# A change to a kernel

A Trainium2 kernel in raw Bass. Each change is traced through the code before it is run; then its result is given, and at the end why.

## The inputs

The reference program's inputs, by name, type and shape:

~~~text
x: float32 [8, 256, 256]
ctx_1024: float32 [8, 120, 256]
mask_1x1xSxS2_ik0: int32 [1, 1, 256, 120]
L0_xattn_w_q: float32 [256, 256]
L0_xattn_w_k: float32 [256, 256]
L0_xattn_w_v: float32 [256, 256]
L0_xattn_w_o: float32 [256, 256]
L0_ffn_gate_w: float32 [256, 64]
L0_ffn_shared_gate_w: float32 [256, 1]
L0_ffn_shared_gate_up_w: float32 [256, 1024]
L0_ffn_shared_down_w: float32 [512, 256]
L0_ffn_expert_gate_up_w: float32 [64, 256, 256]
L0_ffn_expert_down_w: float32 [64, 128, 256]
L1_xattn_W_q: float32 [256, 256]
L1_xattn_b_q: float32 [256]
L1_xattn_W_k: float32 [256, 256]
L1_xattn_b_k: float32 [256]
L1_xattn_W_v: float32 [256, 256]
L1_xattn_b_v: float32 [256]
L1_xattn_W_o: float32 [256, 256]
L1_xattn_b_o: float32 [256]
L1_ffn_gate_weight: float32 [32, 256]
L1_ffn_gate_bias: float32 [32]
L1_ffn_w_gate: float32 [32, 256, 128]
L1_ffn_w_up: float32 [32, 256, 128]
L1_ffn_w_down: float32 [32, 128, 256]
L1_ffn_shared_w_gate: float32 [256, 128]
L1_ffn_shared_w_up: float32 [256, 128]
L1_ffn_shared_w_down: float32 [128, 256]
L1_ffn_anchor_w_gate: float32 [16, 256, 64]
L1_ffn_anchor_w_up: float32 [16, 256, 64]
L1_ffn_anchor_w_down: float32 [16, 64, 256]
~~~

## The kernel

This version passes the check below. Parts that the changes do not touch are left out, as marked.

~~~python
import numpy as np
import concourse.bass as bass
from concourse import mybir
from contextlib import ExitStack
F32 = mybir.dt.float32
I32 = mybir.dt.int32
U32 = mybir.dt.uint32
ALU = mybir.AluOpType
ACT = mybir.ActivationFunctionType
AX = mybir.AxisListType
P = 128
D = 256
# ... lines 13 to 16 left out
ROW = 280
E0 = 64
CAP = 128
R1 = 32
NA = 16
E1 = R1 + NA
T1 = 127
TA = 31
# ... lines 25 to 31 left out
NB1 = 8
# ... lines 33 to 36 left out
DUM = R1 * SEG
# ... lines 38 to 43 left out
NTL = T1 + TA
# ... lines 45 to 48 left out
def constants():
# ... lines 50 to 53 left out
    parts = [
# ... lines 55 to 63 left out
        ("nb1", np.broadcast_to(BIG1 - P * (SEG * j + (j >= R1))[:, :E1], (P, E1))),
        ("part", p),
        ("pad", np.full((P, 8), NEG)),
# ... lines 67 to 75 left out
ORDER = list(range(NTL))
# ... lines 77 to 85 left out
    def __init__(self, engine, sems):
        self.engine, self.sems, self.had = engine, sems, {}
    def wait_ge(self, name, n):
        if n > self.had.get(name, 0):
            self.engine.wait_ge(self.sems[name], n)
            self.had[name] = n
class Chain:
    def __init__(self, sem):
        self.sem, self.n = sem, 0
    def up(self):
        self.n += 1
        return self.sem, 1
WNAMES = ["wq0", "wk0", "wv0", "wo0", "wq1", "wk1", "wv1", "wo1"]
SIGNALS = (
    ["l_c", "l_ct", "l_mask", "l_wr0", "l_s0", "l_sd", "l_small", "out"]
    + [f"l_x{i}" for i in range(4)] + ["l_" + n for n in WNAMES]
# ... lines 102 to 108 stand in the diff
    + ["a_own", "a_kt", "a_ln", "a_ht", "a_q", "a_ex", "a_pt", "a_rc", "a_ln2", "a_h2t", "a_d", "a_sig", "a_ew", "a_sco"]
    + ["a_ss", "a_sl", "a_gu", "a_yt", "a_fin"]
    + ["dv", "d_ln", "d_h", "d_v", "d_cap", "d_mx", "d_pt", "d_cx", "d_x", "d_ln2", "d_hr", "d_lg", "d_sn", "d_sel", "d_ps"]
    + ["d_sum", "d_ri", "d_as", "d_add", "d_xt", "d_wc", "d_di", "d_ac", "d_kt", "d_bq", "d_xc", "d_tot", "d_pad", "d_cnt"]
    + ["d_tab", "d_xf", "d_out", "d_md", "d_m", "d_yt", "rx7"]
)
def build(nc, a, out):
    place = constants()[1]
    ncst = sum(n for _, n in place.values())
    buf0 = nc.dram_tensor("buf0", [E0 * P, ROW], F32)
    buf1 = nc.dram_tensor("buf1", [(DUM_A + 1) * P, ROW], F32)
    yb0 = nc.dram_tensor("yb0", [(2048 + P) * Q, D], F32)
    yb1 = nc.dram_tensor("yb1", [2048 * 6, D], F32)
    yba = nc.dram_tensor("yba", [2048, D], F32)
    x_d = a["x"].rearrange("b s d -> (b s) d").rearrange("(n p) d -> p n d", p=P)
    out_d = out.rearrange("b s d -> (b s) d").rearrange("(n p) d -> p n d", p=P)
    with ExitStack() as ctx:
        def sb(name, shape, dt=F32):
            return ctx.enter_context(nc.sbuf_tensor(name, shape, dt))
        PS = ctx.enter_context(nc.psum_tensor("PS", [P, 8, 512], F32))
        C = sb("C", [P, ncst])
        def cst(name):
            o, n = place[name]
            return C[:, o:o + n]
        ident, upper, ones = cst("ident"), cst("upper"), cst("ones")
        X = sb("X", [P, NT, D])
        H2T = sb("H2T", [P, 2, NT * P])
# ... lines 136 to 142 stand in the diff
        WC = sb("WC", [P, 8])
        DI = sb("DI", [P, NTL], I32)
        TE = sb("TE", [P, NTL])
        TI = sb("TI", [P, NTL], I32)
        JK = sb("JK", [P, 2, 2, 8])
        SS_ = sb("SS_", [P, 2, 512])
        AS_ = sb("AS_", [P, 4, 512])
        BO = sb("BO", [P, D])
        BQK = sb("BQK", [P, 4])
        GB = sb("GB", [P, R1])
        WR1 = sb("WR1", [P, 2, R1])
        SIG = sb("SIG", [P, NT])
        ST = sb("ST", [P, 4, 2, 6])
        MV = sb("MV", [P, 4, 2, 2])
        NW = sb("NW", [P, 4, 2, 2])
        MX = sb("MX", [P, 3, 8])
# ... lines 159 to 173 left out
        TU = sb("TU", [P, NTL], I32)
# ... lines 175 to 212 left out
        BV = reg(D)
        RP = reg(256).rearrange("p (s e) -> p s e", s=4)
        SEL = reg(256).rearrange("p (s e) -> p s e", s=4)
        EQ = reg(12 * R1).rearrange("p (s n) -> p s n", s=2)
# ... lines 217 to 227 left out
        YTS = [YT[:, i, :] for i in range(3)] + [AS_[:, 3, 0:D], AS_[:, 3, D:2 * D], AS_[:, 2, D:2 * D]]
        YTS0 = YTS[0:3] + [R[:, NR - 3 * ROW - D * i:NR - 3 * ROW - D * (i - 1)] for i in (3, 2, 1)]
        SG0L = R[:, late:late + 2048].rearrange("p (c n) -> p c n", c=2)
        SD0L = R[:, late + 2048:late + 3072].rearrange("p (c n) -> p c n", c=4)
        SD0B = BX[:, :, :].rearrange("p s n -> p (s n)")[:, 0:1024].rearrange("p (c n) -> p c n", c=4)
        W1 = R[:, 0:24576].rearrange("p (e n) -> p e n", e=R1)
        WA = R[:, 24576:28672].rearrange("p (l n) -> p l n", l=NA)
        WD = R[:, 28672:32768].rearrange("p (l n) -> p l n", l=NA)
        YF = R[:, 0:NT * 1536].rearrange("p (s n) -> p s n", s=NT)
        YA = R[:, 24576:24576 + NT * D].rearrange("p (s n) -> p s n", s=NT)
        CM3 = SG0R[:, 0:E1 * 16].rearrange("p (e j) -> p e j", j=16)
        PADF = SG0R[:, E1 * 16:E1 * 17]
        h2f = H2T[:, :, :].rearrange("p c n -> p (c n)")
        RX = h2f[:, 0:NB1 * ROW].rearrange("p (s n) -> p s n", s=NB1)
        MEQ = h2f[:, 2304:2304 + 8 * BATCH].rearrange("p (j k) -> p j k", k=8)
# ... lines 243 to 248 stand in the diff
        sd1 = WS1[:, 512:768]
        yv0 = yb0.rearrange("(t k) d -> t (k d)", k=Q)
        yv1 = yb1.rearrange("(t k) d -> t (k d)", k=6)
        yv1p = yv1.rearrange("(n p) m -> p n m", p=P)
        yva = yba.rearrange("(n p) d -> p n d", p=P)
        buf1t = buf1.rearrange("(u p) r -> u p r", p=P)
        S = {name: ctx.enter_context(nc.semaphore(name)) for name in SIGNALS}
        def chunks(name):
            return a[name].rearrange("(c p) n -> p c n", p=P)
        def aw(l, i):
            return (AW1 if l else AW0)[:, i, :, :]
        def key_bank(l, c, half):
            return 2 * c + half if l else ((2, 3), (4, 6))[c][half]
        def ps_scores(l, u, half):
            return PS[:, (2 * u + half) % 3 if l else half, :].rearrange("p (h k) -> p h k", k=P)[:, :, 0:SK]
# ... lines 264 to 268 left out
        def two(ap):
            return ap.rearrange("p (c t) -> p c t", c=2)
        def mm(e, out_, pairs):
            for i, (left, right) in enumerate(pairs):
                m = e.matmul(out_, left, right, start=(i == 0), stop=(i == len(pairs) - 1))
            return m
        def tr2(e, out_, src):
            e.transpose(out_[:, 0:128], src[:, 0:128], ident)
            return e.transpose(out_[:, 128:256], src[:, 128:256], ident)
# ... lines 278 to 282 left out
                if next(g, "end") == "end":
                    active.remove(g)
        def result(i):
            j = i - E0
            s = i % NYT if j < 0 else j % NYT
            return s, i // NYT + 1 if j < 0 else (E0 - s + NYT - 1) // NYT + j // NYT + 1
        def all_back(w, i):
            for k in range(i - NYT + 1, i + 1):
                s, n = result(k)
                w.wait_ge(f"yt{s}", 16 * n)
        def routed(i):
            return ORDER[i] < T1
        def landed(i):
            s = i % NB1
            return arrival(s), 16 * (i // NB1 + 1 + (len(range(s, E0, NBX)) if s < NBX else 0))
# ... lines 298 to 304 stand in the diff
            return MS[:, j // BATCH % 2, j % BATCH, 1:2]
        class Numbers:
            def __init__(self, engine, table, routed_most, anchor_most):
                self.engine, self.table, self.most, self.had = engine, table, (routed_most, anchor_most), {}
            def of(self, i):
                o = ORDER[i]
                kind, first, size = (0, 0, T1) if o < T1 else (1, T1, TA)
                b = (o - first) // 4
                if (kind, b) not in self.had:
                    at = first + 4 * b
                    self.had.pop((kind, b - 2), None)
                    self.had[kind, b] = nc.values_load_multi_w_load_instructions(
                        self.table[0:1, at:min(at + 4, first + size)], engines=[self.engine], min_val=0,
                        max_val=self.most[kind], skip_runtime_bounds_check_because="the table holds minima with this bound",
                        bass_reorder=False)[1]
                return self.had[kind, b][(o - first) % 4]
        def width(i):
            return P if ORDER[i] < T1 else 64
# ... lines 323 to 352 left out
        def _(e):
            w = Once(e, S)
            def attention(l, behind, ready):
# ... lines 356 to 368 left out
                if l:
                    w.wait_ge("d_xt", E0)
                    w.wait_ge("d_ac", E0)
# ... lines 372 to 376 left out
                def keys_out(c, halves=(0, 1)):
                    for half in halves:
                        mm(e, PS[:, key_bank(l, c, half), 0:480],
                           [(wk[:, k, c * P:c * P + P], CT[:, k, half * 480:half * 480 + 480]) for k in range(2)]).then_inc(
                               S["s_kt"], 1)
                def values_out(b):
                    w.wait_ge(f"l_{WNAMES[4 * l + 2]}", 16)
                    m = bank("v", b, sem="d_v", n=8 * l + b + 1)
                    mm(e, m[0:SK, :], [(CT[:, k, b * SK:b * SK + SK], wv[:, k, :]) for k in range(2)]).then_inc(S["s_v"], 1)
                def rows_in(b, i):
                    w.wait_ge("l_c", 16)
                    w.wait_ge("d_h", 16 * l + 2 * b + i + 1)
                    tr2(e, bank("ht", 2 * b + i, sem="a_ht", n=16 * l + 2 * b + i + 1), HH[:, b % 2, i, :]).then_inc(S["s_tr"], 1)
                def queries(b, c):
# ... lines 391 to 393 left out
                    mm(e, m, [(wq[:, k, c * P:c * P + P], HT[:, b % 2, k, :]) for k in range(2)]).then_inc(S["s_q"], 1)
# ... lines 395 to 405 left out
                def scores(u):
# ... lines 407 to 414 left out
                    for c in range(2):
                        for half in range(2):
                            r = slice(64 * half, 64 * half + 64)
# ... lines 418 to 457 left out
                def finish(n, active):
# ... lines 459 to 467 left out
                    mm(e, bank("wo", n, sem="d_x", n=16 * l + n + 1), pairs).then_inc(S["s_wo"], 1)
                    yield from pause(11)
                    w.wait_ge("d_hr", 16 * l + n + 1)
                    tr2(e, bank("h2t", n, sem="a_h2t", n=16 * l + n + 1), HR[:, n % 6, 0:D]).then_inc(S["s_h2t"], 1)
                    yield from pause(3)
                    w.wait_ge("a_h2t", 16 * l + n + 1)
                    if l == 0:
                        w.wait_ge("l_wr0", 16)
                        m = bank("rt", n, sem="d_lg", n=n + 1)
                        mm(e, m[:, 0:65], [(H2T[:, i, n * P:n * P + P], WR0[:, i, :]) for i in range(2)]).then_inc(S["s_rt"], 1)
                        yield from pause(6)
                    else:
                        w.wait_ge("l_small", 128)
                        m = bank("rt", n, sem="a_sco", n=n + 1)
                        mm(e, m[:, 0:R1], [(H2T[:, i, n * P:n * P + P], WR1[:, i, :]) for i in range(2)]).then_inc(S["s_rt"], 1)
                        yield from pause(14)
                    wd = E1 if l else 64
# ... lines 485 to 492 left out
                    mm(e, m[:, 0:wd], [(upper, SEL[:, s, 0:wd]), (ones, SUM[:, k, 0:wd])]).then_inc(S["s_ps"], 1)
# ... lines 494 to 531 left out
                def last_downs():
                    yield from pause(18)
                    for j in range(4):
                        n = 4 * BESIDE + j
                        w.wait_ge("l_sd", 16)
                        mm(e, bank("dn", n, sem="d_add", n=n + 1),
                           [(AS_[:, i, j * P:j * P + P], SD0B[:, i, :]) for i in range(4)]).then_inc(S["s_dn"], 1)
                        yield from pause(6)
                def tables():
# ... lines 541 to 544 left out
                    mm(e, m[:, 0:E1], [(ones, SUM[:, 0, 0:E1])]).then_inc(S["s_tot"], 1)
# ... lines 546 to 549 left out
                    for o, col in ((0, 3), (NTL, 2)):
                        e.matmul(m[:, o:o + T1], CNT[:, col:col + 1].broadcast_to([P, P]), ident[:, 0:T1], start=True, stop=True)
                        x = e.matmul(m[:, o + T1:o + NTL], CNT[:, col + 4:col + 5].broadcast_to([P, P]), ident[:, 0:TA],
# ... lines 553 to 555 left out
            def shared(l, nchunk, gate, up, down, ready, groups):
                k = nchunk * groups[0]
                for g in groups:
# ... lines 559 to 573 left out
                    for i in range(nchunk):
                        if k > 1:
# ... lines 576 to 580 left out
                            mm(e, PS[:, 2 * ws, :], [(gate(c, i), rhs[c]) for c in range(2)])
                            mm(e, PS[:, 2 * ws + 1, :], [(up(c, i), rhs[c]) for c in range(2)]).then_inc(S["s_gu"], 1)
                        k += 1
                        yield from pause(6)
                    for j in range(4):
# ... lines 586 to 589 left out
                        mm(e, PS[:, bk, 0:256],
# ... lines 591 to 611 left out
            def turn_rows(i):
                j = i if i < E0 else i - E0
                w.wait_ge(f"bx{i % NBX}", 16 * (i // NBX + 1))
                if j > 1:
                    w.wait_ge("d_xt", i - 1)
                tr2(e, PS[:, j % 2, 0:256], BXS[i % NBX][:, 0:D]).then_inc(S["s_ta"], 1)
# ... lines 618 to 621 left out
            def shared_step(what, k):
                if what == "down":
# ... lines 624 to 627 left out
                    mm(e, PS[:, 6 + j % 2, 0:256],
# ... lines 629 to 634 left out
                if what == "gate":
                    w.wait_ge("a_ss", k)
                    mm(e, PS[:, 6, :], [(SG0L[:, c, i * P:i * P + P], rhs[c]) for c in range(2)])
                else:
                    w.wait_ge("d_as", k)
                    mm(e, PS[:, 7, :], [(SG0L[:, c, 512 + i * P:512 + i * P + P], rhs[c]) for c in range(2)]).then_inc(
                        S["s_gu"], 1)
            w.wait_ge("a_h2t", 16)
            for i in range(-FRONT, E0 + 3):
# ... lines 644 to 648 left out
                if 0 <= i - 1 < E0:
                    j = i - 1
                    s = j % NEW
                    w.wait_ge("d_xt", j + 1)
                    w.wait_ge(f"ew{s // 2}", 32 * (j // NEW + 1))
                    if j > 1:
                        w.wait_ge("d_ac", j - 1)
                    for o in range(2):
                        x = mm(e, PS[:, 2 + j % 2, o * P:o * P + P],
                               [(EWR[s][:, k * 256 + o * P:k * 256 + o * P + P], XT[:, j % 3, k, :]) for k in range(2)])
                    x.then_inc(S["s_g"], 1)
                if 0 <= i - 3 < E0:
                    j = i - 3
                    w.wait_ge("d_ac", j + 1)
                    if j > 1:
                        w.wait_ge("a_yt", j - 1)
                    e.matmul(PS[:, 4 + j % 2, 0:256], AC[:, j % 3, :], EWR[j % NEW][:, 512:768], start=True, stop=True).then_inc(
                        S["s_y"], 1)
            w.wait_ge("d_xt", E0)
            w.wait_ge("d_ac", E0)
            w.wait_ge("a_yt", E0)
            for i in range(4):
                k, rhs = 4 * BESIDE + i, [H2T[:, c, BESIDE * 512:BESIDE * 512 + 512] for c in range(2)]
                w.wait_ge("d_as", k - 1)
                mm(e, PS[:, 2 * (k % 2), :], [(SG0L[:, c, i * P:i * P + P], rhs[c]) for c in range(2)])
                mm(e, PS[:, 2 * (k % 2) + 1, :], [(SG0L[:, c, 512 + i * P:512 + i * P + P], rhs[c]) for c in range(2)]).then_inc(
                    S["s_gu"], 1)
            def shared_behind():
                def half(g, weights):
# ... lines 678 to 684 left out
                    return mm(e, PS[:, 2 * (g % 2) + (weights is su1), :],
# ... lines 686 to 705 left out
                half(2, su1).then_inc(S["s_gu"], 1)
                yield from pause(5)
                downs(1)
                yield
                half(3, sg1)
                yield from pause(3)
                half(3, su1).then_inc(S["s_gu"], 1)
                yield from pause(4)
                downs(2)
                yield
                downs(3)
            ready1 = set()
            attention(1, [shared_behind()], ready1)
            w.wait_ge("d_tab", 1)
            w.wait_ge("d_add", 32)
            w.wait_ge("d_as", 20)
# ... lines 722 to 746 stand in the diff
                    if not routed(j):
                        w.wait_ge("p_at", 1)
                    left, src = (AC, W1[:, bass.ds(regs[j], 1), 512:768]) if routed(j) else (ACA, WD[:, bass.ds(regs[j], 1), :])
                    e.matmul(PS[:, 4 + j % 2, 0:256], left[:, j % 3, :], src.rearrange("p a n -> p (a n)"),
                             start=True, stop=True).then_inc(S["s_y"], 1)
            w.wait_ge("d_xt", E0 + NTL)
            w.wait_ge("d_ac", E0 + NTL)
            w.wait_ge(*scaled1(NTL - 2))
            w.wait_ge(*scaled1(NTL - 1))
            for at, n in enumerate(SUMMED):
                e.matmul(PS[:, at, 0:256], ident, X[:, n, :], start=True, stop=False)
            for at, n in enumerate(SUMMED):
                w.wait_ge(f"w1_{n // 2}", 32)
                for k in range(6):
                    e.matmul(PS[:, at, 0:256], ident, YF[:, n, k * D:k * D + D], start=False, stop=False)
            for at, n in enumerate(SUMMED):
                w.wait_ge(f"ya{n // 4}", 16)
                e.matmul(PS[:, at, 0:256], ident, YA[:, n, :], start=False, stop=True).then_inc(S["s_fin"], 1)
        @block.sync
        def _(e):
            w = Once(e, S)
            def clears():
                w.wait_ge("p_z", 1)
                b0f = buf0.rearrange("a b -> (a b)").rearrange("(p r n) -> p r n", p=P, n=ROW)
                y0f = yb0.rearrange("a b -> (a b)").rearrange("(p r n) -> p r n", p=P, n=D)
                for r in range(0, 64, 8):
                    e.dma_start(b0f[:, r:r + 8, :], Z[:, :].unsqueeze(1).broadcast_to([P, 8, ROW])).then_inc(S["z_b0"], 16)
                for k in range(17):
                    w.wait_ge("s_s", 2 * k + 2)
                    rs = slice(4 * k, 4 * k + 4)
                    e.dma_start(y0f[:, rs, :], Z[:, 0:D].unsqueeze(1).broadcast_to([P, 4, D])).then_inc(S["z_y0"], 16)
# ... lines 778 to 802 left out
            def w1_load(g):
                es = slice(4 * g, 4 * g + 4)
                e.dma_start(W1[:, es, :], a["w1"][:, es, :]).then_inc(S[f"w1_{g}"], 16)
# ... lines 806 to 819 left out
            def bx0_load(i):
                if i >= NBX:
                    w.wait_ge("s_ta", i - NBX + 1)
# ... lines 823 to 842 left out
            w.wait_ge("s_ta", E0)
# ... lines 844 to 869 left out
            def pad(x):
                w.wait_ge("d_pad", 1)
                r = e.value_load(PAD[0:1, x:x + 1], min_val=0, max_val=DUM_A * P)
                e.dma_start(buf1[bass.ds(r, P), :], Z[:, :]).then_inc(S["pad_s"], 16)
            for x in range(8):
                pad(x)
            def bx1_load(i):
                w.wait_ge("d_tab", 1)
                r = e.value_load(TU[0:1, ORDER[i]:ORDER[i] + 1], min_val=0, max_val=DUM_A)
                if i == 0:
                    for n in range(NT - 6, NT):
                        scattered(w, 1, n)
                    w.wait_ge("z_dum", 32)
                    w.wait_ge("s_dn", 32)
                    w.wait_ge("s_gu", 20)
                if i == 0:
                    w.wait_ge("pad_s", 16 * 8)
                elif i == 8:
                    w.wait_ge("pad_t", 16 * 4)
                elif i == 12:
                    w.wait_ge("pad_a", 16 * 8)
                elif i == 20:
                    w.wait_ge("pad_b", 16 * 4)
# ... lines 893 to 900 stand in the diff
                e.dma_start(RX[:, i % NB1, :], buf1t[bass.ds(r, 1), :, :].rearrange("a p r -> (a p) r")).then_inc(
                    S[arrival(i % NB1)], 16)
            def yf_load(n):
                if n == 0:
                    w.wait_ge("s_y", E0 + ROUTED)
                    all_back(w, E0 + ROUTED - 1)
                e.dma_start(YF[:, 2 * n:2 * n + 2, :], yv1p[:, 2 * n:2 * n + 2, :]).then_inc(S[f"w1_{n}"], 16)
            for i in range(NB1):
                bx1_load(i)
# ... lines 910 to 917 stand in the diff
            yf_load(4)
            yf_load(5)
            w.wait_ge("s_y", E0 + NTL)
            all_back(w, E0 + NTL - 1)
            for g in (0, 1, 3, 2):
                e.dma_start(YA[:, 4 * g:4 * g + 4, :], yva[:, 4 * g:4 * g + 4, :]).then_inc(S[f"ya{g}"], 16)
            for g in range(2):
                w.wait_ge("d_out", g + 1)
                e.dma_start(out_d[:, 4 * g:4 * g + 4, :], X[:, 4 * g:4 * g + 4, :]).then_inc(S["out"], 16)
        @block.gpsimd
        def _(e):
            w = Once(e, S)
            e.memset(Z[:, :], 0.0).then_inc(S["p_z"], 1)
            e.memset(VAR, 0.0).then_inc(S["p_va"], 1)
            e.memset(SUM[:, :, :], 0.0).then_inc(S["p_set"], 1)
# ... lines 933 to 994 left out
            e.memset(ACA[64:128, :, :], 0.0).then_inc(S["p_at"], 1)
            w.wait_ge("d_pad", 1)
            for x in range(24, 32):
                r = e.value_load(PAD[0:1, x:x + 1], min_val=0, max_val=DUM_A * P)
                e.dma_start(buf1[bass.ds(r, P), :], Z[:, :]).then_inc(S["pad_c"], 16)
            for i in range(NTL):
                yb, bound = (yb1, 2048 * 6 - 1) if ORDER[i] < T1 else (yba, 2047)
                put_back(E0 + i, yb, bound)
        @block.scalar
        def _(e):
# ... lines 1005 to 1010 left out
            def attention(l, behind, ready):
# ... lines 1012 to 1031 left out
                def rows_in(b, i):
# ... lines 1033 to 1035 left out
                    e.copy(HT[:, b % 2, :, i * P:i * P + P], two(misc(l, "ht", 2 * b + i))).then_inc(S["a_ht"], 1)
# ... lines 1037 to 1101 left out
                def finish(n, active):
# ... lines 1103 to 1110 left out
                    e.copy(H2T[:, :, n * P:n * P + P], two(misc(l, "h2t", n))).then_inc(S["a_h2t"], 1)
# ... lines 1112 to 1122 left out
                    else:
                        yield from pause(2)
                        w.wait_ge("s_rt", 16 + n + 1)
                        e.activation(T1_[:, s, 0:R1], misc(l, "rt", n)[:, 0:R1], ACT.Exp, scale=-1.0).then_inc(S["a_sco"], 1)
# ... lines 1127 to 1139 left out
                    elif slot == 2 and here and l == 0:
                        exps(u, 0)
                    elif slot == 3:
                        if 0 <= v < NU:
                            turned(v, 0)
                        if here and l:
                            exps(u, 1)
                    elif slot == 4:
                        if 0 <= v < NU and l == 0:
                            turned(v, 1)
                        if here and l == 0:
                            exps(u, 1)
                    if slot == 2 and u % 2 and 0 <= u - 2 < NU:
                        rest((u - 3) // 2)
                sweep(l, main, prepare, finish, None, behind)
            def pad(x):
# ... lines 1156 to 1162 stand in the diff
                    while NT - 1 not in ready:
                        yield
                    for i in range(nchunk):
                        ws = k % 2
                        yield from pause(3)
                        w.wait_ge("s_gu", (0, 16)[l] + k + 1)
                        if k > 1:
                            w.wait_ge("d_as", (0, 16)[l] + k - 1)
                        e.activation(SS_[:, ws, :], PS[:, gu_bank(l, k), :], ACT.Silu).then_inc(S["a_ss"], 1)
                        k += 1
                        yield from pause(3)
                    yield from pause(12)
            ready0 = set()
            attention(0, [shared(0, 4, ready0, range(EARLY))], ready0)
            def yt_out(i):
                w.wait_ge("s_y", i + 1)
# ... lines 1179 to 1185 left out
            for i in range(-FRONT, E0 + 3):
                if 0 <= i - 1 < E0:
                    j = i - 1
                    w.wait_ge("s_g", j + 1)
                    if j > 1:
                        w.wait_ge("d_ac", j - 1)
                    e.activation(SL[:, j % 2, :], PS[:, 2 + j % 2, 0:P], ACT.Silu).then_inc(S["a_sl"], 1)
                what, k = beside(i, 1)
                if what == "up":
                    w.wait_ge("s_gu", k + 1)
                    w.wait_ge("d_as", k - 1)
                    e.activation(SS_[:, k % 2, :], PS[:, 6, :], ACT.Silu).then_inc(S["a_ss"], 1)
# ... lines 1198 to 1202 left out
            def shared_behind():
                def gate(g):
                    w.wait_ge("s_gu", 16 + g + 1)
                    w.wait_ge("d_as", 16 + g - 1)
                    e.activation(SS_[:, g % 2, :], PS[:, 2 * (g % 2), :], ACT.Silu).then_inc(S["a_ss"], 1)
                yield from pause(18)
                gate(0)
                yield
                gate(1)
                yield from pause(14)
                for x in range(8, 12):
                    pad(x)
                yield
                gate(2)
                yield from pause(2)
                for x in range(12, 16):
                    pad(x)
                yield from pause(5)
                gate(3)
                yield
                for x in range(16, 20):
                    pad(x)
# ... lines 1225 to 1231 stand in the diff
                pad(x)
            w.wait_ge("s_wo", 32)
            w.wait_ge("d_tab", 1)
            w.wait_ge("d_ri", 32)
            w.wait_ge("d_as", 20)
            who = Numbers(mybir.EngineType.Activation, TI, R1 - 1, NA - 1)
            def weights_copy(j):
                src = (W1 if routed(j) else WA)[:, bass.ds(who.of(j), 1), 0:4 * width(j)]
                w.wait_ge(*group_of(j))
                if j % 4 > 1:
                    w.wait_ge("s_dn", 32)
                if j > 3:
                    w.wait_ge("s_g", E0 + j - 3)
                e.copy(WG[j % 4][:, 0:4 * width(j)], src.rearrange("p a n -> p (a n)")).then_inc(S["a_gu"], 1)
            def scale_even(j):
                w.wait_ge("s_y", E0 + j + 1)
                w.wait_ge("d_m", j // BATCH + 1)
                slot, n = result(E0 + j)
                w.wait_ge(f"yt{slot}", 16 * (n - 1))
                if slot > 2:
# ... lines 1252 to 1276 stand in the diff
            def send(g):
                e.dma_start(out_d[:, 4 * g:4 * g + 4, :], X[:, 4 * g:4 * g + 4, :]).then_inc(S["out"], 16)
            for at in range(4):
                summed(at)
            w.wait_ge("a_fin", 4)
            send(3)
            summed(4)
            w.wait_ge("a_fin", 5)
            w.wait_ge("d_out", 3)
            send(2)
            w.wait_ge("out", 64)
        @block.vector
        def _(e):
            w = Once(e, S)
            dv = Chain(S["dv"])
            pos_done = set()
            def attention(l, route, rows, behind, ready):
# ... lines 1294 to 1303 left out
                def cap_values():
# ... lines 1305 to 1307 left out
                    e.tensor_scalar(CAPM, MF, NEG, -NEG, ALU.mult, ALU.add).then_inc(*dv.up())
                    w.wait_ge("dv", dv.n)
                    e.scalar_tensor_tensor(out=CAPM, in0=MF, scalar=-1.0e9, in1=CAPM, op0=ALU.mult, op1=ALU.add).then_inc(*dv.up())
                    w.wait_ge("dv", dv.n)
                def keys_in():
                    for odd, half in ((0, 0), (0, 1), (1, 0), (1, 1)):
                        w.wait_ge("s_kt", 4 * l + half + 3)
                        src = PS[:, key_bank(l, 1, half), 0:480].rearrange("p (b k) -> p b k", b=4)
                        for side in range(2 * odd, 2 * odd + 2):
                            dst, keep = KALL[:, odd, 1, 4 * half:4 * half + 4, side % 2, :], cst("side")[:, side:side + 1]
                            if l == 0:
                                e.tensor_scalar(dst, src, keep, None, ALU.mult).then_inc(S["d_kt"], 1)
                            else:
                                e.tensor_scalar(dst, src, BQK[:, 3:4], keep, ALU.add, ALU.mult).then_inc(S["d_kt"], 1)
# ... lines 1322 to 1339 left out
                def prepare(b):
                    s = b % 2
                    yield from stats([2 * b, 2 * b + 1], s)
                    for i in range(2):
# ... lines 1344 to 1348 left out
                        e.tensor_scalar(HH[:, s, i, :], X[:, 2 * b + i, :], MV[:, s, i, 0:1], NW[:, s, 1, i:i + 1],
                                        ALU.subtract, ALU.mult).then_inc(S["d_h"], 1)
# ... lines 1351 to 1368 left out
                def highest(u, half):
                    z, hs = u % 3, slice(4 * half, 4 * half + 4)
# ... lines 1371 to 1390 left out
                def divide(n):
# ... lines 1392 to 1396 left out
                    e.tensor_tensor(CXT[:, s, :, :], two(PS[:, 6, 0:256]), two(RCT[:, s, :]), ALU.mult).then_inc(S["d_cx"], 1)
                def finish(n, active):
# ... lines 1399 to 1406 left out
                    e.tensor_scalar(HR[:, n % 6, 0:D], X[:, n, :], MV[:, gs, 0, 0:1], NW[:, gs, 1, 0:1],
                                    ALU.subtract, ALU.mult).then_inc(S["d_hr"], 1)
# ... lines 1409 to 1441 left out
            def shared(l, nchunk, ready, add, groups):
                k = nchunk * groups[0]
                for g in groups:
                    while NT - 1 not in ready:
                        yield
                    for i in range(nchunk):
# ... lines 1448 to 1453 left out
                        e.tensor_tensor(AS_[:, z, :], SS_[:, ws, :], PS[:, gu_bank(l, k) + 1, :], ALU.mult).then_inc(S["d_as"], 1)
# ... lines 1455 to 1461 left out
            def route0(n):
# ... lines 1463 to 1477 left out
                e.tensor_scalar(SC1[:, s, 0:1], M8[:, s, 0:1], -1.0, None, ALU.mult).then_inc(S["d_sn"], 1)
# ... lines 1479 to 1496 left out
                e.tensor_scalar(hr[:, 272:280], EW8[:, s, :], SC1[:, s, 2:3], None, ALU.mult).then_inc(*dv.up())
            def rows0(n):
# ... lines 1499 to 1501 left out
                e.scalar_tensor_tensor(out=T1_[:, s, :], in0=PO, scalar=float(CAP), in1=SEL[:, s, :],
                                       op0=ALU.is_lt, op1=ALU.mult).then_inc(*dv.up())
# ... lines 1504 to 1510 left out
                e.tensor_tensor(KEY[:, s, :], T1_[:, s, :], T2_[:, s, :], ALU.mult).then_inc(*dv.up())
# ... lines 1512 to 1518 left out
                e.tensor_scalar(RI[:, n % 6, :], K8[:, s, :], -1.0, BIG, ALU.mult, ALU.add).then_inc(S["d_ri"], 1)
            def add0(n, bank):
                add0_from(n, PS[:, bank, 0:256])
            def add0_from(n, down):
                e.scalar_tensor_tensor(out=X[:, n, :], in0=down, scalar=SIG[:, n:n + 1], in1=X[:, n, :],
                                       op0=ALU.mult, op1=ALU.add).then_inc(S["d_add"], 1)
# ... lines 1525 to 1529 left out
            e.tensor_scalar(BKM[:, :], cst("side"), BQK[:, 2:3], None, ALU.mult).then_inc(S["d_bq"], 1)
            e.tensor_scalar(BQK[:, 0:2], BQK[:, 0:2], 0.25, None, ALU.mult).then_inc(S["d_bq"], 1)
# ... lines 1532 to 1534 left out
            def matches(i, scalar, part):
                j = i if i < E0 else i - E0
                ids, dd, ww = (BXS[i % NBX][:, o:o + 8] for o in (256, 264, 272))
                e.scalar_tensor_tensor(out=JK[:, j % 2, 0, :], in0=ids, scalar=scalar, in1=dd, op0=ALU.is_equal, op1=ALU.mult,
# ... lines 1539 to 1542 left out
                e.scalar_tensor_tensor(out=JK[:, j % 2, 1, :], in0=ids, scalar=scalar, in1=ww, op0=ALU.is_equal, op1=ALU.mult,
# ... lines 1544 to 1550 left out
            def xt_copy(i):
                j = i if i < E0 else i - E0
                w.wait_ge("s_ta", i + 1)
                if j > 2:
                    w.wait_ge("s_g", i - 2)
                e.tensor_copy(XT[:, j % 3, :, :], two(PS[:, j % 2, 0:256])).then_inc(S["d_xt"], 1)
            w.wait_ge("z_y0", 16 * 17)
            w.wait_ge("z_b0", 16 * 8)
            for i in range(-FRONT, E0 + 3):
                if 0 <= i < E0:
                    xt_copy(i)
                    w.wait_ge(f"bx{i % NBX}", 16 * (i // NBX + 1))
                    matches(i, float(i), i % Q)
                if 0 <= i - 1 < E0:
                    j = i - 1
                    w.wait_ge("a_sl", j + 1)
                    if j > 2:
                        w.wait_ge("s_y", j - 2)
                    e.tensor_tensor(AC[:, j % 3, :], SL[:, j % 2, :], PS[:, 2 + j % 2, P:2 * P], ALU.mult).then_inc(S["d_ac"], 1)
                what, k = beside(i, 1)
                if what == "up":
# ... lines 1572 to 1574 left out
                    e.tensor_tensor(AS_[:, k % 4, :], SS_[:, k % 2, :], PS[:, 7, :], ALU.mult).then_inc(S["d_as"], 1)
# ... lines 1576 to 1588 left out
            def last_gated(i):
# ... lines 1590 to 1593 left out
                e.tensor_tensor(AS_[:, i, :], SS_[:, k % 2, :], PS[:, 2 * (k % 2) + 1, :], ALU.mult).then_inc(S["d_as"], 1)
            def route1(n):
                s, z = n % 4, n % 2
                hr = HR[:, n % 6, :]
                sco, scb, mk = T1_[:, s, 0:R1], T2_[:, s, 0:R1], KEY[:, s, 0:40]
                idf, gs = hr[:, 256:264], GS[:, s, 0:10]
                yield
                e.tensor_copy(mk[:, R1:40], cst("pad")[:, 0:8]).then_inc(*dv.up())
# ... lines 1602 to 1638 left out
                e.scalar_tensor_tensor(
                    out=mk[:, 0:R1].rearrange("p (g k) -> p g k", g=4),
                    in0=CNTG[:, s, :].unsqueeze(2).broadcast_to([P, 4, 8]), scalar=-1.0e30,
                    in1=scb.rearrange("p (g k) -> p g k", g=4), op0=ALU.mult, op1=ALU.add).then_inc(*dv.up())
# ... lines 1643 to 1663 left out
                e.tensor_tensor(SEL[:, s, 0:R1], RP[:, s, 16:16 + R1], mk[:, 0:R1], ALU.not_equal).then_inc(*dv.up())
# ... lines 1665 to 1669 left out
                e.tensor_tensor(eq, idf[:, 0:6].unsqueeze(2).broadcast_to([P, 6, R1]),
                                cst("iota")[:, 0:R1].unsqueeze(1).broadcast_to([P, 6, R1]), ALU.is_equal).then_inc(*dv.up())
# ... lines 1672 to 1674 left out
                e.tensor_scalar(SEL[:, s, R1:E1], cst("iota")[:, 0:NA], SC1[:, s, 4:5], None, ALU.is_equal).then_inc(
# ... lines 1676 to 1681 left out
                e.tensor_tensor(eq, eq, sco.unsqueeze(1).broadcast_to([P, 6, R1]), ALU.mult).then_inc(*dv.up())
                t = dv.n
                e.tensor_scalar(idf[:, 6:7], SC1[:, s, 4:5], float(R1), None, ALU.add).then_inc(*dv.up())
# ... lines 1685 to 1702 left out
                e.tensor_scalar(hr[:, 272:278], EW8[:, s, 0:6], SC1[:, s, 2:3], 0.2, ALU.mult, ALU.mult).then_inc(*dv.up())
# ... lines 1704 to 1711 left out
            def rows1(n):
# ... lines 1713 to 1720 left out
                e.tensor_tensor(KEY[:, s, 0:E1], SEL[:, s, 0:E1], T2_[:, s, 0:E1], ALU.mult).then_inc(*dv.up())
# ... lines 1722 to 1728 left out
                e.tensor_scalar(RI[:, n % 6, :], K8[:, s, :], -1.0, BIG1, ALU.mult, ALU.add).then_inc(S["d_ri"], 1)
                pos_done.add(n)
            def shared_behind():
                def gated(g):
# ... lines 1733 to 1735 left out
                    e.tensor_tensor(AS_[:, g, :], SS_[:, g % 2, :], PS[:, 2 * (g % 2) + 1, :], ALU.mult).then_inc(S["d_as"], 1)
                def add(g):
                    for j in (0, 2):
                        n = 4 * g + j
                        w.wait_ge("s_dn", 16 + n + 2)
                        e.tensor_tensor(X[:, n:n + 2, :], two(PS[:, (4, 6)[j // 2], :]), X[:, n:n + 2, :], ALU.add).then_inc(
# ... lines 1742 to 1757 left out
            def tables():
# ... lines 1759 to 1767 left out
                two_ = ((slice(0, R1), R1 - 1, 0, DUM), (slice(R1, E1), NA - 1, SEG_A, DUM_A))
                for es, top, lowest, dummy in two_:
                    e.tensor_tensor_scan(CUM[:, es], ones[:, 0:es.stop - es.start], TIL[:, es], 0.0, ALU.mult, ALU.add).then_inc(
# ... lines 1771 to 1775 left out
                for i, (es, top, lowest, dummy) in enumerate(two_):
                    c = CNT[:, 4 * i:4 * i + 4]
                    e.tensor_scalar(CMP[:, es], CUM[:, es], part, 0.0, ALU.is_le, ALU.add, accum_out=c[:, 0:1]).then_inc(*dv.up())
                    e.scalar_tensor_tensor(out=PADF[:, es], in0=CUM[:, es], scalar=part, in1=TIL[:, es], op0=ALU.is_le,
                                           op1=ALU.mult, accum_out=c[:, 1:2]).then_inc(*dv.up())
                    yield
                w.wait_ge("dv", dv.n)
                for i, (es, top, lowest, dummy) in enumerate(two_):
                    c = CNT[:, 4 * i:4 * i + 4]
                    e.tensor_scalar(c[:, 2:3], c[:, 0:1], float(SEG), c[:, 1:2], ALU.mult, ALU.subtract).then_inc(*dv.up())
# ... lines 1786 to 1793 left out
                e.tensor_copy(TI[:, :], m[:, 0:NTL]).then_inc(*dv.up())
                e.tensor_copy(TE[:, 0:T1], m[:, 0:T1]).then_inc(*dv.up())
                e.tensor_scalar(TE[:, T1:NTL], m[:, T1:NTL], float(R1), None, ALU.add).then_inc(*dv.up())
                e.tensor_copy(TU[:, :], m[:, NTL:2 * NTL]).then_inc(S["d_tab"], 1)
# ... lines 1798 to 1804 left out
            def yf_add(n):
                yl = YF[:, n, :]
                w.wait_ge(f"w1_{n // 2}", 32)
# ... lines 1808 to 1825 left out
            def find(b, n, part):
                i = BATCH * b
                rows = RX[:, i % NB1:i % NB1 + n, :]
# ... lines 1829 to 1834 left out
                elif part == 1:
                    w.wait_ge("dv", equal[b])
                    e.tensor_tensor(MDW[:, 0:n, :, :], rows[:, :, 264:280].rearrange("p j (c k) -> p j c k", c=2),
                                    MEQ[:, 0:n, :].unsqueeze(2).broadcast_to([P, n, 2, 8]), ALU.mult).then_inc(S["d_md"], 1)
                elif part == 2:
                    w.wait_ge("d_md", b + 1)
                    if b > 1:
                        w.wait_ge(*scaled1(BATCH * (b - 1) - 2))
                        w.wait_ge(*scaled1(BATCH * (b - 1) - 1))
                    e.tensor_reduce(MS[:, b % 2, 0:n, :], MDW[:, 0:n, :, :], AX.X, ALU.add).then_inc(*dv.up())
                    found.append(dv.n)
                else:
                    w.wait_ge("dv", found[b])
                    e.tensor_scalar(DI[:, i:i + n], MS[:, b % 2, 0:n, 0], OFF, None, ALU.add).then_inc(S["d_m"], 1)
            def scale_odd(j):
                w.wait_ge("s_y", E0 + j + 1)
                slot, n = result(E0 + j)
                w.wait_ge(f"yt{slot}", 16 * (n - 1))
                if slot > 2:
                    w.wait_ge("s_dn", 32)
                e.tensor_scalar(YTS[slot], PS[:, 4 + j % 2, 0:256], weight1(j), None, ALU.mult).then_inc(S["d_yt"], 1)
# ... lines 1856 to 1882 stand in the diff
                pass
            for g in range(3):
                ns = slice(4 * g, min(4 * g + 4, 11))
                w.wait_ge(f"ya{g}", 16)
                w.wait_ge("d_xf", min(4 * g + 4, 11))
                e.tensor_tensor(X[:, ns, :], X[:, ns, :], YA[:, ns, :], ALU.add).then_inc(S["d_out"], 1)
def by_partition(gate, up, down=None):
    n = gate.shape[0]
    both = np.stack([gate.reshape(n, 2, P, -1), up.reshape(n, 2, P, -1)], 3)
    a = both.transpose(2, 0, 1, 3, 4).reshape(P, n, -1)
    return a if down is None else np.concatenate([a, down.transpose(1, 0, 2)], 2)
def by_strips(wo):
    return np.concatenate([wo[:P], wo[P:].reshape(4, 32, -1)[[1, 0, 3, 2]].reshape(P, -1)], 0)
def kernel(**inputs):
    import concourse.bacc as _bacc
# ... lines 1898 to 1900 left out
    arrays = {
        "x": g["x"],
        "cst": constants()[0],
        "ctxT": c(g["ctx_1024"].reshape(NB * SK, D).T),
# ... lines 1905 to 1913 left out
        "ew": np.concatenate([g["L0_ffn_expert_gate_up_w"].reshape(E0, 2, P, D).transpose(0, 2, 1, 3).reshape(E0, P, 2 * D),
# ... lines 1915 to 1918 left out
        "wa": by_partition(g["L1_ffn_anchor_w_gate"], g["L1_ffn_anchor_w_up"]),
        "wd": np.pad(g["L1_ffn_anchor_w_down"].transpose(1, 0, 2), ((0, 64), (0, 0), (0, 0))),
# ... lines 1921 to 1927 left out
    out = nc.dram_tensor("out_0", (NB, 256, D), F32, kind="ExternalOutput").ap()
# ... lines 1929 to 1931 left out
~~~

## The check

Each version is built for the chip and then run in the instruction-level simulator with its race detector on. The run must end, and the outputs must be finite and agree with the reference within bounds. A version can fail by a data race, a semaphore race, a deadlock, NaN or inf, wrong values, a read of memory that it has not written, or a refusal by the build. The simulator fills memory that was never written with NaN and refuses most reads of bytes that still belong to an earlier tile. The race detector takes semaphore waits and drains, with what follows from them, as order. Queue order serves between TensorE's matmuls and transposes, except in the row-tile case below; on another engine it does not order a compute instruction's write after an earlier compute instruction's read, whatever the distance. It also counts as data races, when nothing orders them, two engines on one PSUM bank and 32-partition quadrant, reads included; two matmuls from different row tiles of one tiling mode into one bank and quadrant; and two Pool instructions in which different Q7 cores both read or both write the same 16 partitions, the cores being counted from each operand's start partition. A wait on an engine's compute instruction covers its earlier compute instructions. Most reads of SBUF or PSUM bytes last written under another tensor's name are refused, padding included.

## Change 1, to the kernel above

~~~diff
--- before.py
+++ after.py
@@ -102,7 +102,7 @@
     + [f"sc{i}" for i in range(6)] + ["z_b0", "z_y0", "z_dum"]
     + [f"ew{i}" for i in range(NEW // 2)] + [f"bx{i}" for i in range(NBX)] + [f"yt{i}" for i in range(NYT)]
     + [f"yl{i}" for i in range(3)] + [f"w1_{i}" for i in range(8)] + ["wa"]
-    + ["pad_s", "pad_t", "pad_a", "pad_b", "pad_c", "pad_d"] + [f"ya{i}" for i in range(4)]
+    + ["pad_s", "pad_t", "pad_a", "pad_b", "pad_c"] + [f"ya{i}" for i in range(4)]
     + ["p_z", "p_va", "p_set", "p_y", "p_xc", "p_at"]
     + ["s_kt", "s_tr", "s_q", "s_v", "s_s", "s_t", "s_o", "s_wo", "s_h2t", "s_rt", "s_ps"]
     + ["s_gu", "s_dn", "s_ta", "s_g", "s_y", "s_tot", "s_tab", "s_fin"]
@@ -136,7 +136,7 @@
         WS1 = sb("WS1", [P, 768])
         BX = sb("BX", [P, 4, ROW])
         XT = sb("XT", [P, 3, 2, P])
-        SL = sb("SL", [P, 2, P])
+        SL = sb("SL", [P, 4, P])
         AC = sb("AC", [P, 3, P])
         YT = sb("YT", [P, 3, D])
         DF = sb("DF", [P, 4])
@@ -243,6 +243,7 @@
         MDW = h2f[:, 2368:2368 + 16 * BATCH].rearrange("p (j c k) -> p j c k", c=2, k=8)
         MS = h2f[:, 2432:2432 + 4 * BATCH].rearrange("p (b j c) -> p b j c", b=2, c=2)
         ACA = h2f[:, 2560:2944].rearrange("p (s n) -> p s n", s=3)
+        XT1 = h2f[:, 2944:3968].rearrange("p (s c t) -> p s c t", s=4, c=2)
         WG = [SS_[:, 0, :], SS_[:, 1, :], AS_[:, 0, :], AS_[:, 1, :]]
         sg1 = WS1[:, 0:256].rearrange("p (c n) -> p c n", c=2)
         su1 = WS1[:, 256:512].rearrange("p (c n) -> p c n", c=2)
@@ -298,7 +299,11 @@
         def arrival(s):
             return f"bx{s}" if s < NBX else "rx7"
         def group_of(i):
-            return (f"w1_{min(ORDER[i] // 4, 7)}", 16) if routed(i) else ("wa", 16 * 16)
+            return (f"w1_{min(ORDER[i] // 4, 7)}", 16) if routed(i) else ("wa", 16 * 4)
+        def turned1(j):
+            return PS[:, (0, 1, 6)[j % 3], 0:256]
+        def hidden1(j):
+            return PS[:, (2, 3, 7)[j % 3], :]
         def scaled1(j):
             return ("d_yt", j // 2 + 1) if j % 2 else ("a_yt", E0 + j // 2 + 1)
         def weight1(j):
@@ -722,25 +727,25 @@
             w.wait_ge("a_sco", 16)
             w.wait_ge("d_cx", 32)
             regs = {}
-            for i in range(NTL + 3):
+            for i in range(NTL + 4):
                 if i < NTL:
                     regs[i] = e.value_load(TI[0:1, ORDER[i]:ORDER[i] + 1], min_val=0, max_val=(R1 if routed(i) else NA) - 1)
                     w.wait_ge(*landed(i))
-                    if i > 1:
-                        w.wait_ge("d_xt", E0 + i - 1)
-                    tr2(e, PS[:, i % 2, 0:256], RX[:, i % NB1, 0:D]).then_inc(S["s_ta"], 1)
-                if 0 <= i - 1 < NTL:
-                    j, wd = i - 1, width(i - 1)
+                    if i > 2:
+                        w.wait_ge("d_xt", E0 + i - 2)
+                    tr2(e, turned1(i), RX[:, i % NB1, 0:D]).then_inc(S["s_ta"], 1)
+                if 0 <= i - 2 < NTL:
+                    j, wd = i - 2, width(i - 2)
                     w.wait_ge("d_xt", E0 + j + 1)
                     w.wait_ge("a_gu", j + 1)
-                    if j > 1:
-                        w.wait_ge("d_ac", E0 + j - 1)
+                    if j > 2:
+                        w.wait_ge("d_ac", E0 + j - 2)
                     for o in range(2 if routed(j) else 1):
-                        x = mm(e, PS[:, 2 + j % 2, o * P:o * P + P],
-                               [(WG[j % 4][:, 2 * wd * k + o * P:2 * wd * k + o * P + P], XT[:, j % 3, k, :]) for k in range(2)])
+                        x = mm(e, hidden1(j)[:, o * P:o * P + P],
+                               [(WG[j % 4][:, 2 * wd * k + o * P:2 * wd * k + o * P + P], XT1[:, j % 4, k, :]) for k in range(2)])
                     x.then_inc(S["s_g"], 1)
-                if 0 <= i - 3 < NTL:
-                    j = i - 3
+                if 0 <= i - 4 < NTL:
+                    j = i - 4
                     w.wait_ge("d_ac", E0 + j + 1)
                     if j > 1:
                         w.wait_ge(*scaled1(j - 2))
@@ -893,8 +898,7 @@
                 elif i == 24:
                     w.wait_ge("pad_c", 16 * 8)
                 elif i == FIRST_A:
-                    w.wait_ge("pad_s", 16 * 16)
-                    w.wait_ge("pad_d", 16 * 8)
+                    w.wait_ge("pad_s", 16 * 24)
                 if i >= NB1:
                     w.wait_ge("s_ta", E0 + i - NB1 + 1)
                     w.wait_ge("d_md", (i - NB1) // BATCH + 1)
@@ -910,8 +914,8 @@
             for i in range(NTL + 3):
                 if i + NB1 < NTL:
                     bx1_load(i + NB1)
-                if 10 <= i < 42 and i % 4 == 2:
-                    pad(R1 + (i - 10) // 4)
+                if 10 <= i < 106 and i % 6 == 4:
+                    pad(R1 + (i - 10) // 6)
                 n, off = divmod(i - ROUTED - 5, 5)
                 if n >= 0 and off == 0:
                     yf_load((0, 1, 6, 2, 3, 7)[n])
@@ -1156,7 +1160,7 @@
                 w.wait_ge("d_pad", 1)
                 r = e.value_load(PAD[0:1, x:x + 1], min_val=0, max_val=DUM_A * P)
                 e.dma_start(buf1[bass.ds(r, P), :], Z[:, :]).then_inc(
-                    S["pad_t" if x < 12 else "pad_b" if 20 <= x < 24 else "pad_d" if x >= R1 else "pad_a"], 16)
+                    S["pad_t" if x < 12 else "pad_b" if x >= 20 else "pad_a"], 16)
             def shared(l, nchunk, ready, groups):
                 k = nchunk * groups[0]
                 for g in groups:
@@ -1225,7 +1229,7 @@
             ready1 = set()
             attention(1, [shared_behind()], ready1)
             def wa_load(g):
-                ls = slice(2 * g, 2 * g + 2)
+                ls = slice(8 * g, 8 * g + 8)
                 e.dma_start(WA[:, ls, :], a["wa"][:, ls, :]).then_inc(S["wa"], 16)
                 e.dma_start(WD[:, ls, :], a["wd"][:, ls, :]).then_inc(S["wa"], 16)
             for x in range(20, 24):
@@ -1252,25 +1256,22 @@
                     w.wait_ge("s_dn", 32)
                 e.activation(YTS[slot], PS[:, 4 + j % 2, 0:256], ACT.Copy, scale=weight1(j)).then_inc(S["a_yt"], 1)
             weights_copy(0)
-            weights_copy(1)
-            for i in range(NTL + 3):
-                if 22 <= i < 46 and i % 3 == 1:
-                    wa_load((i - 22) // 3)
-                if 10 <= i < 42 and i % 4 == 0:
-                    pad(R1 + 8 + (i - 12) // 4)
-                if i + 2 < NTL:
-                    weights_copy(i + 2)
-                if 0 <= i - 1 < NTL:
-                    j = i - 1
+            for i in range(NTL + 5):
+                if i in (22, 34):
+                    wa_load((i - 22) // 12)
+                if 0 <= i - 5 < NTL and i % 2:
+                    scale_even(i - 5)
+                if i + 1 < NTL:
+                    weights_copy(i + 1)
+                if 0 <= i - 2 < NTL:
+                    j = i - 2
                     w.wait_ge("s_g", E0 + j + 1)
-                    if j > 1:
-                        w.wait_ge("d_ac", E0 + j - 1)
+                    if j > 3:
+                        w.wait_ge("d_ac", E0 + j - 3)
                     if routed(j):
-                        e.activation(SL[:, j % 2, :], PS[:, 2 + j % 2, 0:P], ACT.Silu).then_inc(S["a_sl"], 1)
+                        e.activation(SL[:, j % 4, :], hidden1(j)[:, 0:P], ACT.Silu).then_inc(S["a_sl"], 1)
                     else:
-                        e.activation(SL[64:P, j % 2, :], PS[0:64, 2 + j % 2, 0:P], ACT.Silu).then_inc(S["a_sl"], 1)
-                if 0 <= i - 3 < NTL and i % 2:
-                    scale_even(i - 3)
+                        e.activation(SL[64:P, j % 4, :], hidden1(j)[0:64, 0:P], ACT.Silu).then_inc(S["a_sl"], 1)
             def summed(at):
                 w.wait_ge("s_fin", at + 1)
                 e.copy(X[:, SUMMED[at], :], PS[:, at, 0:256]).then_inc(S["a_fin"], 1)
@@ -1856,27 +1857,30 @@
             equal, found = [], []
             w.wait_ge("d_tab", 1)
             w.wait_ge("s_gu", 20)
-            for i in range(NTL + 3):
+            for i in range(NTL + 5):
                 b, part = divmod(i, BATCH)
                 n = min(BATCH, NTL - BATCH * b)
+                if 0 <= i - 5 < NTL and i % 2 == 0:
+                    scale_odd(i - 5)
                 if i < NTL:
-                    xt_copy(E0 + i)
+                    w.wait_ge("s_ta", E0 + i + 1)
+                    if i > 3:
+                        w.wait_ge("s_g", E0 + i - 3)
+                    e.tensor_copy(XT1[:, i % 4, :, :], two(turned1(i))).then_inc(S["d_xt"], 1)
                 if n > 0 and part < 3:
                     find(b, n, part)
-                if 0 <= i - 1 < NTL:
-                    j = i - 1
+                if 0 <= i - 3 < NTL:
+                    j = i - 3
                     w.wait_ge("a_sl", E0 + j + 1)
                     if j > 2:
                         w.wait_ge("s_y", E0 + j - 2)
+                    hid = hidden1(j)
                     if routed(j):
-                        e.tensor_tensor(AC[:, j % 3, :], SL[:, j % 2, :], PS[:, 2 + j % 2, P:2 * P], ALU.mult).then_inc(S["d_ac"], 1)
+                        e.tensor_tensor(AC[:, j % 3, :], SL[:, j % 4, :], hid[:, P:2 * P], ALU.mult).then_inc(S["d_ac"], 1)
                     else:
-                        e.tensor_tensor(ACA[0:64, j % 3, :], SL[64:P, j % 2, :], PS[64:P, 2 + j % 2, 0:P], ALU.mult).then_inc(
-                            S["d_ac"], 1)
+                        e.tensor_tensor(ACA[0:64, j % 3, :], SL[64:P, j % 4, :], hid[64:P, 0:P], ALU.mult).then_inc(S["d_ac"], 1)
                 if n > 0 and part == 2:
                     find(b, n, 3)
-                if 0 <= i - 3 < NTL and i % 2 == 0:
-                    scale_odd(i - 3)
                 if i >= ROUTED + 12:
                     next(adding)
             for _ in adding:
~~~

### Trace

1. Hunks in order.
 - SIGNALS drops `pad_d`.
 - `SL` grows from 2 to 4 slots (+1024 bytes per partition).
 - `XT1` is a new view, h2f[2944:3968], of 4 slots.
 - `group_of` waits on `wa` for 64. `turned1` names banks 0, 1, 6 and `hidden1` names banks 2, 3, 7.
 - TensorE loop: transpose i, gate i-2, down i-4, with waits moved.
 - Sync: FIRST_A waits `pad_s` 384. Pads 32.. are issued at i%6==4 for 10..105.
 - Scalar pad semaphore choice drops `pad_d`. `wa_load` moves 8 slots per call, at i = 22 and 34. Scalar loop: scale i-5, weights i+1, Silu i-2.
 - Vector loop: scale_odd i-5, XT1 copy i, product i-3, running to NTL+4.

2. Pads. Sync issues i = 10, 16, ..., 100, which is 16 calls, x = 32..47, and E1 = 48. With the first 8 that makes 24, and 16*24 = 384 matches `w.wait_ge("pad_s", 16 * 24)`. Scalar pads keep 8..11 on `pad_t` (64), 12..19 on `pad_a` (128) and 20..23 on `pad_b` (64), as waited. Could the FIRST_A wait come before a pad on its own queue? bx1_load(FIRST_A) is issued at sync iteration FIRST_A-8. `ORDER = list(range(NTL))` puts the first anchor at 127, so iteration 119, after 100. The definition of FIRST_A is left out; under the printed ORDER the count closes. At i==0 only 8 pads are issued on `pad_s`, so 128 has one meaning.

3. Do PAD and Z survive until iteration 100? Their declarations are left out. Printed SBUF writes between iterations 38 and 100 go to RX, MEQ, MDW, MS, XT1, SL, AC, YTS, WG and DI, all except XT1 and the two new SL slots already cycling while the old pads ran; the WA/WD loads are issued before, at 22 and 34. XT1 is a slice of H2T, which held live layer data. No printed write newly reaches them.

4. `wa`. `wa_load(0)` at 22 and (34-22)//12 = 1 at 34 cover slots 0..7 and 8..15. Each call has two DMAs, so 4*16 = 64. The wait needs the full total, so no partial count can satisfy it. At iteration 22 the scalar queue has already waited for gates of layer 1, long after attention. The first anchor is copied at iteration 126.

5. XT1 bytes. H2T has 2*16*128 = 4096 floats. ACA ends at 2944 and XT1 at 3968, so they are disjoint. Who still reads H2T there? The layer 1 gates and router matmuls; the vector queue has `w.wait_ge("s_gu", 20)` before its loop, and a wait covers TensorE's earlier instructions. Scalar's H2T copies precede those gates through `a_h2t`. The view keeps the name H2T, and each slot is wholly written before its matmul by `d_xt` E0+j+1.

6. XT1 reuse. Copy i=4 into slot 0 waits `s_g` E0+1, gate 0 done. Copy 157 waits E0+154, gate 153 done, same slot 1. Exact.

7. Banks 0, 1, 6. Transpose 3 into bank 0 waits `d_xt` E0+1, copy 0. Transpose 100 (bank 1) waits E0+98, copy 97. Transpose 2 enters bank 6 with no wait of its own. Earlier readers of 6 and 7: the vector's `d_cx` 32, `d_add` 32 and `d_tab`, and scalar's reads up to `a_sco` 16, are all waited before the loop. The later scalar Silus read banks 0 and 2 and are covered by `d_as` 20. The misc bank table is left out, yet these engine waits cover its readers whatever the bank.

8. Banks 2, 3, 7. Gate 3 into bank 2 waits `d_ac` E0+1. Product 0 waited `a_sl` E0+1, so both readers are finished. Scalar and vector read the bank in turn through `a_sl`. The two `o` groups run one after the other; the Trainium skill's PSUM page says the starting matmul clears written-bits and not data, so columns 0:128 survive the second start.

9. SL and AC. Silu 4 into slot 0 waits `d_ac` E0+1, product 0. Silu 0..3 overwrite layer 0 data whose last vector reads precede `d_tab`, awaited by scalar. Product j waits `s_y` E0+j-2, down j-3, matching three slots. The anchors use SL[64:P] on both sides, 64-row operands as before.

10. WG. Copy j waits `s_g` E0+j-3, gate j-4. Copies 2 and 3 wait `s_dn` 32 for AS_. Gate 0 at TensorE iteration 2 has copy 0 from before the scalar loop.

11. Scaling. Odd i gives even j=i-5 on scalar; even i gives odd j on vector. The last are 156 at i=161 and 157 at i=162. Down j waits `scaled1(j-2)`. MS for batch b: part 3 is at vector iteration 4b+2, and scale_odd of 4b+1 comes at 4b+6. Part 2 at 4b+2 waits for 4b-6 (scalar iteration 4b-1) and 4b-5 (vector iteration 4b), both already passed.

12. Is there a cycle? TensorE iteration i needs product i-4 (vector iteration i-1), copy i-2 (vector i-2) and weights i-2 (scalar i-3). Vector iteration i-1 needs transpose i-1 (TensorE i-1), Silu i-4 (scalar i-2) and down i-6 (TensorE i-2). Scalar i-2 needs gate i-4 (TensorE i-2) and down i-7. Every edge goes back. First trips: vector 0 needs transpose 0; Silu 0 at scalar 2 needs gate 0 at TensorE 2; product 0 at vector 3; down 0 at TensorE 4; scale 0 at scalar 5.

13. Loads. Tile i waits `s_ta` of i-8 and `d_md` of batch (i-8)//4, vector iteration at most i-7. With ROUTED = 127 (definition left out), yf_load(0) at sync 132 needs result 126, scaled at scalar 131, while tiles up to 140 are issued. No block. The W1 readers are finished by `s_y` E0+ROUTED.

14. `next(adding)` ran for i = 139..160, 22 calls; now 139..162, 24. A generator that ends sooner would raise StopIteration in the build. Its body is left out. The trailing `for _ in adding` is there to drain a remainder, so two extra steps are plausible but unproven. Could an early yf wait block progress? TensorE transpose s needs, through down s-5, vector iteration s-2, and copy s-3. For the s = 147 load, the vector may wait inside 146 or later; printed lines do not pin where tile 4 starts.

15. End. SUMMED writes banks from 0 after `d_xt` and `d_ac` totals and both last scalings, which cover all readers. SL growth is small; the SBUF total cannot be formed.

16. Weighing. Counts for pads, anchors, slots and banks all match. The riskiest new access is XT1 over H2T, closed by `w.wait_ge("s_gu", 20)`, together with bank 6, closed by the `d_tab`, `d_cx`, `d_add` and `a_sco` waits. What remains is the unseen length of `adding`, and the unseen SBUF total. The forecast is a pass.

Verdict before the run: it passes the check (chance of passing: 80 in 100).

### Result

The version passed the check. It also gave the right result on a Trainium2 chip.

## Why change 1 passed

A near version failed with a data race:

~~~text
PsumBankConflict: PSUM bank conflict (core 0): PE WRITE(PS) and the earlier DVE READ(PS) both use PSUM bank 0, partitions 0-31, and nothing orders them: the earlier instruction is DVE instruction #1853 and engine PE is only synchronized with DVE instructions through #1852.
Prior Instruction I-22139 : DVE TensorCopy wait:S[s_ta]>=65 out=[dt.float32@H2T_set+2944:[[4096, 128], [1, 256]]] in=[dt.float32@PS_set:[[4096, 128], [1, 256]]]  update:S[d_xt]++1
[cut]
~~~

From that version to this one:

~~~diff
--- before.py
+++ after.py
@@ -302,7 +302,7 @@
             return (f"w1_{min(ORDER[i] // 4, 7)}", 16) if routed(i) else ("wa", 16 * 4)
         def turned1(j):
-            return PS[:, j % 2, 256 * (j // 2 % 2):256 * (j // 2 % 2) + 256]
+            return PS[:, (0, 1, 6)[j % 3], 0:256]
         def hidden1(j):
-            return PS[:, (2, 3, 6, 7)[j % 4], :]
+            return PS[:, (2, 3, 7)[j % 3], :]
         def scaled1(j):
             return ("d_yt", j // 2 + 1) if j % 2 else ("a_yt", E0 + j // 2 + 1)
@@ -732,6 +732,6 @@
                     regs[i] = e.value_load(TI[0:1, ORDER[i]:ORDER[i] + 1], min_val=0, max_val=(R1 if routed(i) else NA) - 1)
                     w.wait_ge(*landed(i))
-                    if i > 3:
-                        w.wait_ge("d_xt", E0 + i - 3)
+                    if i > 2:
+                        w.wait_ge("d_xt", E0 + i - 2)
                     tr2(e, turned1(i), RX[:, i % NB1, 0:D]).then_inc(S["s_ta"], 1)
                 if 0 <= i - 2 < NTL:
@@ -739,6 +739,6 @@
                     w.wait_ge("d_xt", E0 + j + 1)
                     w.wait_ge("a_gu", j + 1)
-                    if j > 3:
-                        w.wait_ge("d_ac", E0 + j - 3)
+                    if j > 2:
+                        w.wait_ge("d_ac", E0 + j - 2)
                     for o in range(2 if routed(j) else 1):
                         x = mm(e, hidden1(j)[:, o * P:o * P + P],
~~~

The tightest place is the transpose target, because the `d_xt` wait before a transpose now proves copy i-3, where it proved copy i-2 before the change. The version keeps `turned1` at `PS[:, (0, 1, 6)[j % 3], 0:256]`, so tile i returns only to the bank of tile i-3, and `w.wait_ge("d_xt", E0 + i - 2)` means copy i-3 is done. Tiles 0, 1 and 2 use banks 0, 1 and 6.

The near version put four tiles into half-banks of banks 0 and 1 and waited `E0 + i - 3`, which proves only copy i-4. Tile i shares its bank with tile i-2, whose copy that wait does not cover. For tiles 2, 3 and 4 nothing else covers it either; from tile 5 on, the `d_ac` wait of down i-5, one TensorE iteration earlier, covers product i-5 and with it VectorE's earlier copy i-2. The message names the read: a DVE TensorCopy with `S[s_ta]>=65` into `H2T_set+2944`, which is copy 0 into `XT1` slot 0. PE was synchronized only through #1852, one short of #1853. The PE writer is cut off; likely it is transpose 2, into the other half of bank 0, with no `d_xt` wait since `i > 3` is false. Transpose 4 would have waited for copy 0.

The rule is that two engines conflict per bank and 32-partition quadrant even at disjoint columns. The message applies it, and the Trainium skill's PSUM page states it as measured on trn2. In this version `hidden1` keeps only 2, 3 and 7, so bank 6 is free for transposes.

The trace in hindsight. Step 7 decided it: three banks, reuse after copy i-3, and earlier readers of banks 6 and 7 covered. One phrase there is false: "with no wait of its own". Transpose 2 also runs `w.wait_ge(*landed(i))`; what it lacks is a `d_xt` wait, and it needs none. Step 9 is too wide where it says that Silu 0..3 overwrite layer 0 data: the printed layer 0 code writes `SL[:, j % 2, :]`, so only slots 0 and 1 held such data, and slots 2 and 3 are new.

Steps 2 and 13 rested on left-out definitions of FIRST_A and ROUTED, step 3 on unseen declarations, and step 11 took BATCH as 4. Step 4 did not look at what earlier occupied the weight slots now loaded sooner. Step 14 left the length of `adding` open and step 15 the SBUF total. The pass settles that the build completes with 24 `next` calls and that memory fits; it also met no fault from the pads or the earlier weight loads.

To carry over. When a change lets TensorE run further ahead of the engine that empties PSUM, count the tiles in flight per bank, not per half-bank, and check that the wait before each write covers the last read anywhere in that bank and quadrant.
